# A change to a kernel

A Trainium2 kernel in Tile for eight cores. Each change is traced through the code before it is run; then its result is given, and at the end why.

## The inputs

From the reference program:

~~~python
kernel_name = 'mk_adaln_d2_jaxref_r8_30acf8'
~~~

The reference program's inputs, by name, type and shape, before any split over the cores:

~~~text
L0_attn_x: bfloat16 [4, 512, 256]
L0_attn_Wq: bfloat16 [256, 256]
L0_attn_Wk: bfloat16 [256, 256]
L0_attn_Wv: bfloat16 [256, 256]
L0_attn_Wo: bfloat16 [256, 256]
L0_attn_bo: bfloat16 [256]
L0_ffn_w_gate: bfloat16 [1024, 256]
L0_ffn_w_up: bfloat16 [1024, 256]
L0_ffn_w_down: bfloat16 [256, 1024]
L0_c: bfloat16 [4, 256]
L0_wmod: bfloat16 [256, 1536]
L1_attn_Wq: bfloat16 [1024, 256]
L1_attn_Wkv: bfloat16 [2048, 256]
L1_attn_q_scale: bfloat16 [128]
L1_attn_k_scale: bfloat16 [128]
L1_attn_Wg: bfloat16 [8, 256]
L1_attn_bg: bfloat16 [8]
L1_attn_Wo: bfloat16 [256, 1024]
L1_ffn_router_w: bfloat16 [8, 256]
L1_ffn_gate_up_proj: bfloat16 [8, 256, 1024]
L1_ffn_down_proj: bfloat16 [8, 512, 256]
L1_ffn_shared_gate_w: bfloat16 [256, 512]
L1_ffn_shared_up_w: bfloat16 [256, 512]
L1_ffn_shared_down_w: bfloat16 [512, 256]
L1_c: bfloat16 [4, 256]
L1_wmod: bfloat16 [256, 1536]
~~~

## The kernel

This version passes the check below. Parts that the changes do not touch are left out, as marked.

~~~python
from contextlib import ExitStack
import numpy as np
import ml_dtypes
from concourse import bass, mybir
from concourse.libnrt import (
    PhysicalAddress,
    get_dma_mask_from_physical,
    logical_to_physical_core_id,
)
from concourse.kernels.custom_comms.operand import DstId, remote_transfer
from concourse.kernels.custom_comms.mesh import tile_mesh_allgather_device
BF = mybir.dt.bfloat16
F32 = mybir.dt.float32
F32R = mybir.dt.float32r
HF = mybir.dt.float16
AF = mybir.ActivationFunctionType
ALU = mybir.AluOpType
AX = mybir.AxisListType
ET = mybir.EngineType
NEG = -1e30
I32 = mybir.dt.int32
GROUPS = [list(range(8))]
ENGINES = [ET.PE, ET.DVE, ET.Activation, ET.Pool, ET.SP]
CAP = 64
def input_shard_spec():
    ab = ("core_a", "core_b")
    return {
        "L0_attn_x": (ab, None, None),
        "L0_c": (ab, None),
        "L1_c": (ab, None),
        "L0_attn_Wq": (None, "hbm"),
        "L0_attn_Wk": (None, "hbm"),
        "L0_attn_Wv": (None, "hbm"),
    }
def _split3(v):
    bf = ml_dtypes.bfloat16
    v = v.astype(np.float32)
    a = v.astype(bf)
    r = v - a.astype(np.float32)
    b = r.astype(bf)
    c = (r - b.astype(np.float32)).astype(bf)
    return a, b, c
def _const_tables():
    bf = ml_dtypes.bfloat16
# ... lines 45 to 58 left out
    for par in range(2):
# ... lines 60 to 65 left out
        tab_b[par, 24, 0:512] = 1
    return tab_a.astype(bf), tab_b
def _moe_table():
    bf = ml_dtypes.bfloat16
    t = np.zeros((128, 648), bf)
    t[:, 0:512] = np.broadcast_to(np.arange(512).astype(np.float16).view(bf), (128, 512))
    t[:, 512:520] = np.broadcast_to((CAP * np.arange(8)).astype(bf), (128, 8))
    i = np.arange(128)
    t[:, 520:648] = (i[:, None] < i[None, :]).astype(bf)
    return t
def kernel(tc, ins, outs):
    nc = tc.nc
# ... lines 78 to 92 left out
    ):
        pools = {}
        def bank(nm, shape=(128, 512), dt=F32, tag="b"):
            return pools[tag].tile(list(shape), dt, name=nm, tag=tag)
        mid = bank
        stack = ExitStack()
        def phase(nm, **bufs):
            stack.close()
            for tag, n in bufs.items():
                pools[tag] = stack.enter_context(tc.psum_pool(name="p" + tag + nm, bufs=n))
        phase("a", b=2, t=1, o=1, f=2)
        x4 = S.tile([128, 4, 256], BF, name="x4", tag="tg2a")
# ... lines 105 to 109 left out
        c2 = S.tile([128, 2, 2], BF, name="c2")
        nc.scalar.dma_start(out=c2[:, 0, :], in_=ins["L0_c"][0, :].rearrange("(p t) -> p t", t=2))
        nc.scalar.dma_start(out=c2[:, 1, :], in_=ins["L1_c"][0, :].rearrange("(p t) -> p t", t=2))
        idall = S.tile([128, 134], F32, name="id32")
        id32 = idall[:, 0:128]
        wm0a = S.tile([128, 2, 512], BF, name="wm0a")
        wm0b = S.tile([128, 2, 1024], BF, name="wm0b", tag="tgva")
        wm1 = S.tile([128, 2, 1536], BF, name="wm1", tag="tg12a")
        def wm(L, t, m):
            if L:
                return wm1[:, t, 256 * m : 256 * m + 256]
            if m < 2:
                return wm0a[:, t, 256 * m : 256 * m + 256]
            return wm0b[:, t, 256 * m - 512 : 256 * m - 256]
        wm0 = ins["L0_wmod"][:, :].rearrange("(p t) f -> p t f", t=2)
        nc.sync.dma_start(out=wm0a[:], in_=wm0[:, :, 0:512])
        wqkv = S.tile([128, 3, 2, 128], BF, name="wqkv")
# ... lines 127 to 129 left out
        cb = S.tile([32, 1152], BF, name="cb", tag="tg3b")
        nc.sync.dma_start(out=cb[:], in_=cb_d[bass.ds(par, 1), :, :].rearrange("o p f -> p (o f)"))
        ca = S.tile([128, 896], BF, name="ca")
        nc.sync.dma_start(out=ca[:], in_=ca_d[bass.ds(par, 1), :, :].rearrange("o p f -> p (o f)"))
        nc.sync.dma_start(out=wm0b[:], in_=wm0[:, :, 512:1536])
        wo0 = S.tile([128, 2, 256], BF, name="wo0")
        nc.sync.dma_start(out=wo0[:], in_=ins["L0_attn_Wo"][:, :].rearrange("(s p) f -> p s f", s=2))
        bo = S.tile([128, 256], BF, name="bo")
        nc.sync.dma_start(out=bo[:], in_=ins["L0_attn_bo"][:].unsqueeze(0).to_broadcast([128, 256]))
        xw = S.tile([128, 3, 256], BF, name="xw")
# ... lines 140 to 144 left out
        gu_n = S.tile([128, 2, 4, 2, 256], BF, name="gu_n", tag="tg8a")
        for i, nm in enumerate(("L0_ffn_w_gate", "L0_ffn_w_up")):
            nc.sync.dma_start(out=gu_n[:, i], in_=ins[nm][:, :].rearrange("(k p t) d -> p k t d", p=128, t=2))
        wd_n = S.tile([128, 2, 1024], BF, name="wd_n", tag="tg4a")
        nc.sync.dma_start(out=wd_n[:], in_=ins["L0_ffn_w_down"][:, :].rearrange("(t p) h -> p t h", p=128))
        qkv_n = S.tile([128, 24, 256], BF, name="qkv_n", tag="tg12b")
        nc.sync.dma_start(out=qkv_n[:, 0:8], in_=ins["L1_attn_Wq"][:, :].rearrange("(h p) d -> p h d", p=128))
        nc.sync.dma_start(out=qkv_n[:, 8:24], in_=ins["L1_attn_Wkv"][:, :].rearrange("(h p) d -> p h d", p=128))
        wo_n = S.tile([128, 2, 1024], BF, name="wo_n", tag="tg4b")
        nc.sync.dma_start(out=wo_n[:], in_=ins["L1_attn_Wo"][:, :].rearrange("(t p) m -> p t m", p=128))
        rg_n = S.tile([16, 256], BF, name="rg_n")
        nc.sync.dma_start(out=rg_n[0:8, :], in_=ins["L1_attn_Wg"][:, :])
        nc.sync.dma_start(out=rg_n[8:16, :], in_=ins["L1_ffn_router_w"][:, :])
        bg = S.tile([128, 8], BF, name="bg")
        nc.sync.dma_start(out=bg[:], in_=ins["L1_attn_bg"][:].unsqueeze(0).to_broadcast([128, 8]))
        qks = S.tile([128, 2], BF, name="qks")
# ... lines 161 to 163 left out
        cm = S.tile([128, 648], BF, name="cm")
# ... lines 165 to 170 left out
        def load_expert(e):
            nc.sync.dma_start(
                out=egl[e // 6][:, e % 6], in_=ins["L1_ffn_gate_up_proj"][e].rearrange("(p t) f -> p t f", t=2)
            )
            nc.sync.dma_start(
                out=edl[e // 4][:, e % 4], in_=ins["L1_ffn_down_proj"][e].rearrange("(j p) f -> p j f", p=128)
            )
        egl[0] = S.tile([128, 6, 2, 1024], BF, name="egu0")
        edl[0] = S.tile([128, 4, 4, 256], BF, name="edn0")
# ... lines 180 to 185 left out
        mhalf = S.tile([128, 8], F32, name="mhalf")
        nc.vector.memset(mhalf[:], -0.5)
        mone = S.tile([128, 4], F32, name="mone")
        nc.gpsimd.memset(mone[:], -1.0)
        ones_b = S.tile([128, 128], BF, name="ones_b")
        nc.vector.memset(ones_b[:], 1.0)
        ones_r = S.tile([128, 2], F32R, name="ones_r")
        nc.vector.memset(ones_r[:].bitcast(F32), 1.0)
        modc, gat, rgat, scol = [None, None], [None, None], [None, None], [None, None]
        def silu_col(L):
            th = S.tile([128, 2], F32, name=f"th{L}")
            nc.scalar.activation(th[:], c2[:, L, :], AF.Tanh, scale=0.5)
            sc = S.tile([128, 2], F32, name=f"sc{L}")
            nc.vector.scalar_tensor_tensor(sc[:], th[:], 1.0, c2[:, L, :], ALU.add, ALU.mult)
            scb = S.tile([128, 2], HF, name=f"scb{L}")
            nc.vector.tensor_scalar(scb[:], sc[:], 0.5, None, ALU.mult)
            scol[L] = scb
        def modulation(L, m0, m1):
# ... lines 204 to 216 left out
            def evac():
                nc.vector.tensor_copy(mc[:, m0:m1].rearrange("p a b -> p (a b)"), pc[:, 0 : 2 * n])
                for m in range(m0, m1):
                    if m in (1, 4):
                        eng = nc.vector if m1 == 2 else nc.gpsimd
                        eng.tensor_scalar(mc[:, m, :], mc[:, m, :], 1.0, None, ALU.add)
                if m1 == 6 and L == 0:
                    gate_cols(L)
            return evac
        gmt = [None, None]
        def gate_cols(L):
            g = modc[L][:].rearrange("p (a b) c -> p a b c", b=3)[:, :, 2, :]
            gm = S.tile([128, 2, 2, 2], F32, name=f"gm{L}")
            gmt[L] = gm
            hi = S.tile([128, 2, 2], F32, name=f"ghi{L}")
            lo = S.tile([128, 2, 2], F32, name=f"glo{L}")
            sg = S.tile([128, 2, 2], F32, name=f"gsgn{L}")
            P = nc.gpsimd
# ... lines 235 to 243 left out
            gd = nc.dram_tensor(f"gate_rows{L}", [4, 256], F32)
# ... lines 245 to 248 left out
            gt = S.tile([128, 2, 2, 256], F32, name=f"gt{L}")
# ... lines 250 to 254 left out
        for L in range(2):
            modc[L] = S.tile([128, 6, 2], F32, name=f"mc{L}")
        def rsqrt(out, x, nm, shape):
            t1 = S.tile(shape, F32, name=nm + "t1")
            t2 = S.tile(shape, F32, name=nm + "t2")
            V = nc.vector
            steps = [
                lambda: V.tensor_scalar(out.bitcast(I32), x.bitcast(I32), -0.5, float(0x5F3759DF), ALU.mult, ALU.add)
            ]
            for _ in range(2):
                steps.append(lambda: V.scalar_tensor_tensor(t1[:], out, -0.5, out, ALU.mult, ALU.mult))
                steps.append(lambda: V.tensor_tensor(t2[:], t1[:], x, ALU.mult))
                steps.append(lambda: V.scalar_tensor_tensor(out, t2[:], 1.5, out, ALU.add, ALU.mult))
            return steps
        def layernorm_T(nm, tiles, emit, cols, pair=False, wide=False, after_stats=None, before_emit=None):
            n = len(tiles)
            st = S.tile([128, n, 6], F32, name=nm + "st")
            mv = S.tile([128, n, 2], F32, name=nm + "mv")
# ... lines 273 to 279 left out
            ve = S.tile([128, n], F32, name=nm + "ve")
            nc.vector.tensor_scalar(ve[:], mv[:, :, 1], 1e-5, None, ALU.add)
            rs = S.tile([128, n], F32, name=nm + "rs")
            nc.gpsimd.tensor_tensor(rs[:], ve[:], mhalf[:, 0:n], ALU.pow)
            nmr = S.tile([128, n], F32, name=nm + "nmr")
# ... lines 285 to 290 left out
            for i, (ap, P) in enumerate(tiles):
                xn = R.tile([128, 256], BF if pair else F32, name=nm + "xn", tag="xn", bufs=3)
# ... lines 293 to 316 left out
        def mod_dve(out, src, mc, s_i, c_i, two):
            nc.vector.tensor_scalar(
                out, src, mc[:, c_i, two : two + 1], mc[:, s_i, two : two + 1], ALU.mult, ALU.add
            )
        def mod_act(out, src, mc, s_i, c_i, two):
            nc.scalar.activation(
                out, src, AF.Identity, bias=mc[:, s_i, two : two + 1], scale=mc[:, c_i, two : two + 1]
            )
        def mod_into(hT, mc, s_i, c_i):
            def emit(two, src):
                n = src.shape[-1]
                (mod_dve, mod_act)[two](hT[:, two, 0:n], src, mc, s_i, c_i, two)
            return emit
        hT = S.tile([128, 2, 2, 512], BF, name="hT", tag="tg_woT")
        h32 = [None, None]
        def emit_a0(two, src):
            h32[two] = R.tile([128, 512], F32, name="h32", tag="r2k", bufs=6)
            if two == 0:
                mod_dve(h32[0][:], src, modc[0], 0, 1, two)
                return
            mod_act(h32[1][:], src, modc[0], 0, 1, two)
            nc.scalar.copy(hT[:, 0, 0, :], h32[0][:])
            nc.vector.tensor_copy(hT[:, 0, 1, :], h32[1][:])
            nc.vector.tensor_tensor(hT[:, 1, 0, :], h32[0][:], hT[:, 0, 0, :], ALU.subtract)
            nc.gpsimd.tensor_tensor(hT[:, 1, 1, :], h32[1][:], hT[:, 0, 1, :], ALU.subtract)
            silu_col(1)
        wz = S.tile([128, 512], BF, name="wz")
        nc.vector.memset(wz[:], 0.0)
        def warm_pe(n, tag="b"):
            pwm = bank("pwm", tag=tag)
            for k in range(n):
                nc.tensor.matmul(pwm[:], ones_b[:], wz[:], start=True, stop=True, skip_group_check=True)
        wpad = S.tile([128, 2, 2, 8, 64], BF, name="wpad", tag="tg2c")
# ... lines 350 to 353 left out
        def a0_after():
            silu_col(0)
            for qk in range(2):
                for two in range(2):
                    src = wqkv[:, qk, two, :].rearrange("p (l d) -> p l d", d=16)
                    nc.scalar.activation(
                        wpad[:, qk, two, :, 0:48].rearrange("p l (r d) -> p l r d", d=16),
                        src.unsqueeze(2).to_broadcast([128, 8, 3, 16]), AF.Copy, scale=1.0 if qk else 0.25,
                    )
        def a0_before():
            modulation(0, 0, 2)()
# ... lines 365 to 368 left out
        QK = S.tile([128, 4, 2, 512], BF, name="QK", tag="tgQK")
        warm_pe(5)
        def proj_pair(p):
# ... lines 372 to 384 left out
            for qk in (1, 0):
                hi = R.tile([128, 512], BF, name="hi", tag="hi", bufs=2)
# ... lines 387 to 390 left out
        vhl = S.tile([128, 4, 8, 33], BF, name="vhl", tag="tgsgu")
        nc.gpsimd.memset(vhl[:, :, :, 32:33], 1.0)
        def proj_v():
            pv_ = bank("pv", (128, 4, 128), tag="f")
            for t in range(4):
                for two in range(2):
                    for hl in range(2):
                        nc.tensor.matmul(
                            pv_[:, t, :], hT[:, hl, two, 128 * t : 128 * t + 128], wqkv[:, 2, two, :],
                            start=(two == 0 and hl == 0), stop=(two == 1 and hl == 1),
                        )
            pvv = pv_[:].rearrange("p t (l d) -> p t l d", d=16)
            nc.scalar.copy(vhl[:, :, :, 0:16], pvv)
            nc.vector.tensor_tensor(vhl[:, :, :, 16:32], pvv, vhl[:, :, :, 0:16], ALU.subtract)
        fill = []
        pools["ftag"] = "f"
        def pair_T(nm, blocks, n):
            out = S.tile([128, n, 2, 128], BF, name=nm, tag="tg_" + nm)
            def group(b0):
                m = min(4, n - b0)
                pt = bank("ptw", (128, 4, 2, 128), BF, tag=pools["ftag"])
                for b in range(m):
                    src = blocks[b0 + b].rearrange("p (q u) -> p q u", u=2)
                    for two in range(2):
                        nc.tensor.transpose(pt[:, b, two, :], src[:, :, two], idb)
                copy = nc.scalar.copy
                return lambda: copy(out[:, b0 : b0 + m], pt[:, 0:m])
            for b0 in range(0, n, 4):
                fill.append(lambda b0=b0: group(b0))
            return out
        guT = pair_T("guT", [gu_n[:, i, k, t, :] for i in range(2) for k in range(4) for t in range(2)], 16)
        wdT = pair_T("wdT", [wd_n[:, t, 256 * k : 256 * k + 256] for k in range(4) for t in range(2)], 8)
        early, fill = fill, []
        qkvT = pair_T("qkvT", [qkv_n[:, h, :] for h in range(24)], 24)
        woT = S.tile([128, 8, 256], BF, name="woT", tag="tg_woT")
        def wo_fill(t):
            pt = bank("ptwo", (128, 8, 128), BF, tag=pools["ftag"])
            for h in range(8):
                nc.tensor.transpose(pt[:, h, :], wo_n[:, t, 128 * h : 128 * h + 128], idb)
            return lambda: nc.scalar.copy(woT[:, :, 128 * t : 128 * t + 128], pt[:])
        fill.append(lambda: wo_fill(0))
        fill.append(lambda: wo_fill(1))
        rgT = S.tile([128, 16, 2], BF, name="rgT")
        def rg_fill():
            prg = bank("prg", (128, 16), tag="f")
            nc.tensor.transpose(prg[:, 0:16], rg_n[:, :].bitcast(F32), id32[0:16, 0:16])
            return lambda: nc.vector.tensor_copy(rgT[:].rearrange("p a b -> p (a b)").bitcast(F32), prg[:, 0:16])
        late, g = fill, early
        fill = [lambda: modulation(0, 2, 6)] + g + [lambda: modulation(1, 0, 6), rg_fill]
        ctxp = S.tile([128, 576, 2], BF, name="ctxp")
# ... lines 441 to 444 left out
        def stage_scores(u):
# ... lines 446 to 462 left out
            nm = R.tile([128, 4], F32, name="nm", tag="nm", bufs=3)
            nc.vector.tensor_reduce(nm[:, 0:nh], ps[:, :, 0:n], AX.X, ALU.max, negate=True)
            st_nm[u] = nm
            st_p[u] = R.tile([128, 1024], HF, name="P", tag="r2k", bufs=6)
            return ps
        def stage_exp(u, ps):
            qt, hl = units[u]
            n = 128 * (qt + 1)
            for i in range(len(hl)):
                nc.scalar.activation(
                    st_p[u][:, n * i : n * i + n], ps[:, i, 0:n], AF.Exp, bias=st_nm[u][:, i : i + 1]
                )
        def stage_transpose(u):
            qt, hl = units[u]
            nb = (qt + 1) * len(hl)
            pt = pools["t"].tile([128, 8, 128], HF, name="pt", tag="t")
            pT = R.tile([128, 8, 128], HF, name="pTa", tag="r2k", bufs=6)
            for b in range(nb):
                nc.tensor.transpose(pt[:, b, :], st_p[u][:, 128 * b : 128 * b + 128], idh)
            nc.vector.tensor_copy(pT[:, 0:nb], pt[:, 0:nb])
            st_pt[u] = pT
        def stage_pv(u):
# ... lines 485 to 487 left out
            if first:
                st_po[qt] = pools["o"].tile([128, 8, 33], F32, name="po", tag="o")
# ... lines 490 to 496 left out
            if 7 not in hl:
                return []
            cx = R.tile([128, 8, 16], F32, name="cx", tag="cx")
            def divide():
                ri = R.tile([128, 8], F32, name="ri", tag="ri")
                nc.vector.reciprocal(ri[:], po[:, :, 32])
                ct = R.tile([128, 8, 32], F32, name="ct", tag="ct")
                nc.vector.tensor_tensor(
                    ct[:], po[:, :, 0:32], ri[:].unsqueeze(2).to_broadcast([128, 8, 32]), ALU.mult
                )
                nc.vector.tensor_tensor(cx[:], ct[:, :, 0:16], ct[:, :, 16:32], ALU.add)
            c0 = 64 + 128 * qt
            pcx = []
            def turn():
                pcx.append(bank("pcx", (128, 128), tag="f"))
                nc.tensor.transpose(pcx[0][:], cx[:].rearrange("p a b -> p (a b)"), id32)
            def store():
                nc.scalar.copy(ctxp[:, c0 : c0 + 128, 0], pcx[0][:])
                nc.vector.tensor_tensor(
                    ctxp[:, c0 : c0 + 128, 1], pcx[0][:], ctxp[:, c0 : c0 + 128, 0], ALU.subtract
                )
            divide()
            return [turn, store]
        TT = [(0, 128, 64), (1, 128, 192), (2, 64, 0)]
        x1 = S.tile([128, 3, 256], F32, name="x1", tag="tgx1")
        tmpx = S.tile([128, 256], F32, name="tmpx", tag="tgbog")
        xb = S.tile([128, 3, 256], F32, name="xb", tag="tg3")
        def add_base(psum_ap, base_ap, P):
            nc.tensor.matmul(psum_ap, id32[0:P, 0:P], base_ap, start=True, stop=False, skip_group_check=True)
# ... lines 526 to 572 left out
        junk = S.tile([128, 4], F32, name="junk")
        nc.scalar.activation(junk[0:64, 0:1], mhalf[0:64, 0:1], AF.Silu)
        ctxr = S.tile([128, 2, 320, 2], BF, name="ctxr")
# ... lines 576 to 618 left out
        x1g = S.tile([128, 3, 256], F32, name="x1g", tag="tg3")
# ... lines 620 to 625 left out
        sgu = S.tile([128, 2, 2, 512], BF, name="sgu", tag="tgsgu")
        nc.sync.dma_start(out=sgu[:, 0], in_=ins["L1_ffn_shared_gate_w"][:, :].rearrange("(p t) f -> p t f", t=2))
        nc.sync.dma_start(out=sgu[:, 1], in_=ins["L1_ffn_shared_up_w"][:, :].rearrange("(p t) f -> p t f", t=2))
        sdn = S.tile([128, 4, 256], BF, name="sdn", tag="tg2a")
        nc.sync.dma_start(out=sdn[:], in_=ins["L1_ffn_shared_down_w"][:, :].rearrange("(j p) f -> p j f", p=128))
        egl[1] = S.tile([128, 2, 2, 1024], BF, name="egu1", tag="tgQK")
        edl[1] = S.tile([128, 4, 4, 256], BF, name="edn1", tag="tg8a")
        for e in range(4, 8):
            load_expert(e)
        COLS = [0, 128, 256]
        h2T = S.tile([128, 2, 320], BF, name="h2T")
        def base_f0():
            for i, P, _ in TT:
                nc.tensor.matmul(
                    pyl[i][0:P, :], id32[0:P, 0:P], x1g[0:P, i, :], start=(i != 1), stop=False, skip_group_check=True
                )
        layernorm_T("f0", [(x1[0:P, i, :], P) for i, P, _ in TT], mod_into(h2T, modc[0], 3, 4), COLS, pair=True, after_stats=lambda: warm_pe(2), before_emit=base_f0)
        gT = S.tile([128, 8, 320], BF, name="gT", tag="tg5a")
        for j in range(8):
# ... lines 645 to 651 left out
            si = R.tile([128, 320], BF, name="si", tag="si", bufs=2)
# ... lines 653 to 655 left out
        x2 = S.tile([128, 3, 256], F32, name="x2", tag="tg3b")
# ... lines 657 to 669 left out
        h3T = S.tile([128, 2, 384], HF, name="h3T", tag="tg2c")
# ... lines 671 to 673 left out
        x2g = S.tile([128, 2, 256], F32, name="x2g", tag="tgx1")
        for i in range(2):
            nc.gpsimd.tensor_tensor(x2g[:, i, :], x2[:, i, :], rgat[1][:, 0, :], ALU.mult)
        qT = S.tile([128, 8, 256], HF, name="qT", tag="tg4a")
        kT = S.tile([128, 8, 384], HF, name="kT", tag="tg12a")
        sqk = S.tile([128, 1], F32, name="sqk")
        nc.gpsimd.tensor_tensor(sqk[:], qks[:, 0:1], qks[:, 1:2], ALU.mult)
        ksq = S.tile([128, 3, 8, 128], F32, name="ksq", tag="tg12b")
        nk01 = S.tile([128, 2, 8], F32, name="nk01")
        rk01 = S.tile([128, 2, 8], F32, name="rk01")
        nk2 = S.tile([128, 8], F32, name="nk2")
        rk2 = S.tile([128, 8], F32, name="rk2")
        nq = S.tile([128, 2, 8], F32, name="nq")
        rq8 = S.tile([128, 2, 8], F32, name="rq8")
        va = S.tile([128, 3, 8, 128], HF, name="va", tag="tgva")
        def project(nm, w0, kt, hb):
            pk = bank(nm)
            for two in range(2):
                nc.tensor.matmul(
                    pk[:],
                    h3T[:, two, 128 * kt : 128 * kt + 128],
                    qkvT[:, w0 + 4 * hb : w0 + 4 + 4 * hb, two, :],
                    start=(two == 0), stop=(two == 1),
                )
            return pk[:].rearrange("p (h d) -> p h d", d=128)
        pkl = {0: [], 1: [], 2: []}
        def k_square(kt, hbs=(0, 1)):
            P = 64 if kt == 2 else 128
            for hb in hbs:
                pkl[kt].append(project("pk", 8, kt, hb))
                sl = ksq[0:P, kt, 4 * hb : 4 * hb + 4]
                nc.scalar.activation(sl, pkl[kt][hb][0:P], AF.Square)
        def k_sums(kt):
            P = 64 if kt == 2 else 128
            for hb in range(2):
                sl = ksq[0:P, kt, 4 * hb : 4 * hb + 4]
                if kt < 2:
                    nc.vector.tensor_reduce(nk01[:, kt, 4 * hb : 4 * hb + 4], sl, AX.X, ALU.add)
                else:
                    nc.vector.tensor_reduce(nk2[0:P, 4 * hb : 4 * hb + 4], sl, AX.X, ALU.add)
        def k_normal(kt):
            P = 64 if kt == 2 else 128
            kn = R.tile([128, 8, 128], HF, name="kn", tag="r2k", bufs=6)
            pt = []
            def half(hb):
                r = rk01[:, kt, 4 * hb : 4 * hb + 4] if kt < 2 else rk2[0:P, 4 * hb : 4 * hb + 4]
                nc.vector.tensor_tensor(
                    kn[0:P, 4 * hb : 4 * hb + 4], pkl[kt][hb][0:P],
                    r.unsqueeze(2).to_broadcast([P, 4, 128]), ALU.mult,
                )
                if not pt:
                    pt.append(bank("ptk", (128, 8, 128), HF))
                for h in range(4 * hb, 4 * hb + 4):
                    nc.tensor.transpose(pt[0][:, h, 0:P], kn[0:P, h, :], idh[0:P, 0:P])
                hs_ = slice(4 * hb, 4 * hb + 4)
                nc.scalar.copy(kT[:, hs_, 128 * kt : 128 * kt + P], pt[0][:, hs_, 0:P])
            return [lambda: half(0), lambda: half(1)]
        def v_tile(kt, hbs=(0, 1)):
            for hb in hbs:
                nc.scalar.copy(va[:, kt, 4 * hb : 4 * hb + 4], project("pvb", 16, kt, hb))
        pssl = []
        def q_pair(h0):
# ... lines 736 to 742 left out
            sq = R.tile([128, 2, 256], F32R, name="sq", tag="r2k", bufs=6)
            nc.scalar.activation(sq[:], pq[:], AF.Square)
            dst = qT[:, h0 : h0 + 2, :]
            if h0 >= 4:
                nc.scalar.activation(dst, pq[:], AF.Copy, scale=sqk[:, 0:1])
                return sq, None
            return sq, lambda: nc.vector.tensor_scalar(dst, pq[:], sqk[:, 0:1], None, ALU.mult)
        def q_sums(h0, sq):
            if not pssl:
                pssl.append(bank("pss", (128, 2, 8, 2)))
            for h2 in range(2):
                for i in range(2):
                    nc.tensor.matmul(
                        pssl[0][:, i, h0 + h2, :], sq[:, h2, 128 * i : 128 * i + 128], ones_r[:],
                        start=True, stop=True, skip_group_check=True,
                    )
        def interleave(a, b):
            a, b = list(a), list(b)
            while a or b:
                for z in (a, b):
                    if z:
                        z.pop(0)()
        V = nc.vector
# ... lines 766 to 800 left out
        gsig = S.tile([128, 2, 8], F32, name="gsig")
        def out_gates():
            pgt = mid("pgt", (128, 2, 8))
            for i in range(2):
                for two in range(2):
                    nc.tensor.matmul(
                        pgt[:, i, :], h3T[:, two, 64 + 128 * i : 192 + 128 * i], rgT[:, 0:8, two],
                        start=(two == 0), stop=(two == 1), skip_group_check=True,
                    )
            gz = S.tile([128, 2, 8], F32, name="gz")
            nc.vector.tensor_tensor(gz[:], pgt[:], bg[:].unsqueeze(1).to_broadcast([128, 2, 8]), ALU.add)
            nc.scalar.activation(gsig[:], gz[:], AF.Tanh, scale=0.5)
            nc.vector.tensor_scalar(gsig[:], gsig[:], 1.0, 0.5, ALU.add, ALU.mult)
        x3 = S.tile([128, 2, 256], F32, name="x3", tag="tg3")
        asum = S.tile([128, 2, 8], F32, name="asum")
        pa, oT, st_pt1 = [None, None], [None, None], {}
        for i in range(2):
            pa[i] = R.tile([128, 8, 256], HF, name="pa", tag="pT", bufs=2)
            nc.gpsimd.memset(pa[i][:, :, 192:256], 0.0)
        def a_scores(u):
# ... lines 821 to 832 left out
            nm = R.tile([128, 2], F32, name="nm1", tag="nm1", bufs=3)
            nc.vector.tensor_reduce(nm[:], ps[:], AX.X, ALU.max, negate=True)
            nb = R.tile([128, 2], F32, name="nb1", tag="nb1", bufs=3)
            nc.vector.tensor_tensor(nb[:], nm[:], rq8[:, i, h0 : h0 + 2], ALU.mult)
            return ps, nb
        def a_exp(u, ps, nb):
            i, hp = divmod(u, 4)
            h0 = 2 * hp
            for hq in range(2):
                nc.scalar.activation(
                    pa[i][:, h0 + hq, 0:192], ps[:, hq, :], AF.Exp,
                    bias=nb[:, hq : hq + 1], scale=rq8[:, i, h0 + hq : h0 + hq + 1],
                    accum_out=asum[:, i, h0 + hq : h0 + hq + 1],
                )
        def a_norm(u):
            i, hp = divmod(u, 4)
            h0 = 2 * hp
            rr = R.tile([128, 2], F32, name="rr1", tag="rr1", bufs=3)
            nc.vector.reciprocal(rr[:], asum[:, i, h0 : h0 + 2])
            nc.vector.tensor_tensor(rr[:], rr[:], gsig[:, i, h0 : h0 + 2], ALU.mult)
            for hq in range(2):
                dst = pa[i][:, h0 + hq, 0:192]
                eng = nc.vector if hq or u > 5 or u < 2 else nc.gpsimd
                eng.tensor_scalar(dst, dst, rr[:, hq : hq + 1], None, ALU.mult)
        def a_transpose(u):
            i, hp = divmod(u, 4)
            pt = bank("pt1", (128, 2, 2, 128), HF)
            for hq in range(2):
                for ch in range(2):
                    nc.tensor.transpose(
                        pt[:, hq, ch, :], pa[i][:, 2 * hp + hq, 128 * ch : 128 * ch + 128], idh
                    )
            pT = R.tile([128, 2, 2, 128], HF, name="pT1", tag="r2k", bufs=6)
            nc.vector.tensor_copy(pT[:], pt[:])
            st_pt1[u] = pT
        pyl = []
        def a_out(u):
            i, hp = divmod(u, 4)
            for h in (2 * hp, 2 * hp + 1):
                nc.tensor.matmul(
                    pyl[i][:], oT[i][:, h, :], woT[:, h, :], start=False, stop=(h == 7), skip_group_check=True
                )
            if hp == 3:
                nc.vector.tensor_tensor(x3[:, i, :], pyl[i][:], gat[1][:, 0, :], ALU.mult)
        def a_pv(u):
            i, hp = divmod(u, 4)
            pT = st_pt1[u]
            if hp == 0:
                oT[i] = R.tile([128, 8, 128], HF, name="oT", tag="r2k", bufs=6)
                pyl.append(bank("py3", (128, 256)))
                add_base(pyl[i][:], x2g[:, i, :], 128)
            po = bank("po1", (128, 2, 128))
            for hq in range(2):
                for ch in range(2):
                    nc.tensor.matmul(
                        po[:, hq, :], va[:, i + ch, 2 * hp + hq, :], pT[:, hq, ch, :],
                        start=(hq == 0 and ch == 0), stop=(ch == 1), skip_group_check=True,
                    )
            nc.scalar.copy(oT[i][:, 2 * hp : 2 * hp + 2, :], po[:])
        st_a = {0: a_scores(0)}
        out_gates()
        rt32 = S.tile([128, 2, 8], F32, name="rt32")
        nc.gpsimd.tensor_copy(rt32[:], rgT[:, 8:16, :].rearrange("p e u -> p u e"))
        hs2 = S.tile([128, 2, 4, 128], BF, name="hs2", tag="tgx1")
        xe2 = S.tile([128, 2, 8, 2, 128], HF, name="xe2", tag="tg_guT")
        he2 = S.tile([128, 6, 8, 128], BF, name="he2", tag="tg12b")
        ob = S.tile([128, 2, 256], BF, name="ob", tag="tgbog")
        x3g = S.tile([128, 2, 256], F32, name="x3g", tag="tgx3g")
        allo = S.tile([128, 2, 8, 256], BF, name="allo", tag="tg_qkvT")
        ov = outs[0][:, :, :].rearrange("b s f -> (b s) f").rearrange("(r t p) f -> t p r f", p=128, t=2)
        h4l, hF, rt = {}, {}, {}
        ln = {}
        def norm_a(i):
            st = S.tile([128, 6], F32, name=f"f1st{i}")
            mv = S.tile([128, 2], F32, name=f"f1mv{i}")
            ve = S.tile([128, 1], F32, name=f"f1ve{i}")
            rs = S.tile([128, 1], F32, name=f"f1rs{i}")
            nc.vector.bn_stats(st[:], x3[:, i, :])
            nc.vector.bn_aggr(mv[:], st[:])
            nc.vector.tensor_scalar(ve[:], mv[:, 1:2], 1e-5, None, ALU.add)
            nc.gpsimd.tensor_tensor(rs[:], ve[:], mhalf[:, 0:1], ALU.pow)
            ln[i] = mv, rs
        def norm_x(i):
            mv, rs = ln[i]
            xn = R.tile([128, 256], F32, name="f1xn", tag="xn", bufs=3)
            nc.vector.tensor_scalar(xn[:], x3[:, i, :], mv[:, 0:1], rs[:, 0:1], ALU.subtract, ALU.mult)
            ln[i] = xn
        def norm_t(i):
            xn = ln[i]
            h4T = S.tile([128, 2, 128], HF, name=f"h4T{i}")
            h4F = S.tile([128, 2, 128], F32, name=f"h4F{i}")
            h4l[i], hF[i] = h4T, h4F
            xv = xn[:].rearrange("p (q u) -> p q u", u=2)
            pts = [bank("f1pt", (128, 128)) for _ in range(2)]
            for two in range(2):
                nc.tensor.transpose(pts[two][:], xv[:, :, two], id32)
            mod_dve(h4F[:, 0, :], pts[0][:], modc[1], 3, 4, 0)
            mod_act(h4F[:, 1, :], pts[1][:], modc[1], 3, 4, 1)
            nc.gpsimd.tensor_copy(h4T[:, 0, :], h4F[:, 0, :])
        def norm_c(i):
            nc.scalar.copy(h4l[i][:, 1, :], hF[i][:, 1, :])
            nc.gpsimd.tensor_tensor(x3g[:, i, :], x3[:, i, :], rgat[1][:, 1, :], ALU.mult)
        def router(i):
            h4T, h4F = h4l[i], hF[i]
            plg = mid("plg", (128, 8))
            for two in range(2):
                nc.tensor.matmul(plg[:], h4F[:, two, :], rt32[:, two, :], start=(two == 0), stop=(two == 1))
            lg = plg
            mx = S.tile([128, 1], F32, name=f"mx{i}")
            nc.vector.tensor_reduce(mx[:], lg[:], AX.X, ALU.max)
            sgm = S.tile([128, 1], F32, name=f"sgm{i}")
            nc.scalar.activation(sgm[:], mx[:], AF.Tanh, scale=0.5)
            eq = S.tile([128, 8], F32, name=f"eq{i}")
            nc.vector.tensor_scalar(eq[:], lg[:], mx[:, 0:1], None, ALU.is_equal)
            cum = S.tile([128, 8], F32, name=f"cum{i}")
            nc.vector.tensor_tensor_scan(cum[:], eq[:], eq[:], 0.0, ALU.add, ALU.bypass)
            oh = S.tile([128, 8], BF, name=f"oh{i}")
            nc.vector.scalar_tensor_tensor(oh[:], cum[:], 1.0, eq[:], ALU.is_le, ALU.mult)
            sg = S.tile([128, 1], F32, name=f"sg{i}")
            nc.vector.tensor_scalar(sg[:], sgm[:], 1.0, 0.5, ALU.add, ALU.mult)
            rt[i] = oh, sg
        hs, pym = {}, {}
        def shared_pair(i, jj):
            h4T = h4l[i]
            hs[i] = hs2[:, i]
            pgs = mid("pgs", (128, 2, 2, 128))
            for j in range(2):
                f0 = 128 * (2 * jj + j)
                for g in range(2):
                    for two in range(2):
                        nc.tensor.matmul(
                            pgs[:, j, g, :], sgu[:, g, two, f0 : f0 + 128], h4T[:, two, :],
                            start=(two == 0), stop=(two == 1), skip_group_check=True,
                        )
            si = R.tile([128, 2, 128], BF, name="sis", tag="sis", bufs=2)
            nc.scalar.activation(si[:], pgs[:, :, 0, :], AF.Silu)
            return [lambda: nc.vector.tensor_tensor(hs[i][:, 2 * jj : 2 * jj + 2, :], pgs[:, :, 1, :], si[:], ALU.mult)]
        def base(i):
            pym[i] = mid("py4", (128, 256))
            add_base(pym[i][:], x3g[:, i, :], 128)
        def shared_down(i, py=None):
            for j in range(4):
                nc.tensor.matmul(
                    (py or pym[i])[:], hs[i][:, j, :], sdn[:, j, :], start=False, stop=False, skip_group_check=True
                )
        xf = [xe2[:, i].rearrange("p e t c -> p (e t c)") for i in range(2)]
        xs_l = [f[:, 0:1024].rearrange("p (t c) -> p t c", t=2) for f in xf]
        pm_l = [f[:, 1024:1536] for f in xf]
        pmT_l = [f[:, 1536:2048].rearrange("p (c t) -> p c t", c=4) for f in xf]
        he_l = [he2[:, 2 * a : 2 * a + 2].rearrange("p a e t -> p (a e t)").rearrange("p (j c) -> p j c", j=4) for a in range(2)]
        y_l = [he2[:, 4 + a].rearrange("p e t -> p (e t)").bitcast(HF).rearrange("p (c f) -> p c f", c=4) for a in range(2)]
        hm, slot = {}, {}
        counts = S.tile([1, 1], I32, name="counts")
        pcl = []
        def token_major(i):
            pt = bank("pth", (128, 2, 128), HF)
            for two in range(2):
                nc.tensor.transpose(pt[:, two, :], h4l[i][:, two, :], idh)
            hm[i] = S.tile([128, 2, 128], HF, name=f"hm{i}")
            nc.scalar.copy(hm[i][:], pt[:])
        def slots(i):
            oh, sg = rt[i]
            pp = bank("pps", (128, 8))
            nc.tensor.matmul(pp[:], idb, base_slot, start=True, stop=False, skip_group_check=True)
            nc.tensor.matmul(pp[:], earlier, oh[:], start=False, stop=True, skip_group_check=True)
            vv = S.tile([128, 8], F32, name=f"vv{i}")
            v = S.tile([128, 1], F32, name=f"v{i}")
            nc.vector.scalar_tensor_tensor(vv[:], pp[:], 1.0, oh[:], ALU.mult, ALU.mult, accum_out=v[:])
            nc.vector.tensor_scalar(pm_l[i], iota, v[:, 0:1], sg[:, 0:1], ALU.is_equal, ALU.mult)
            v16 = S.tile([128, 1], HF, name=f"v16{i}")
            nc.gpsimd.tensor_copy(v16[:], v[:])
            slot[i] = v16
        def count_max():
            pc = bank("pcn", (1, 2, 8))
            for i in range(2):
                nc.tensor.matmul(pc[:, i, :], ones_b[:, 0:1], rt[i][0][:], start=True, stop=True, skip_group_check=True)
            nc.vector.tensor_reduce(counts[:], pc[:].rearrange("p i e -> p (i e)"), AX.X, ALU.max)
        def dispatch(i):
            px = [bank("px", (128, 512)) for _ in range(2)]
            for two in range(2):
                nc.tensor.matmul(px[two][:], hm[i][:, two, :], pm_l[i], start=True, stop=True)
            nc.scalar.copy(xs_l[i][:, 0, :], px[0][:])
            nc.vector.tensor_copy(xs_l[i][:, 1, :], px[1][:])
        def combiner(i):
            pv = bank("pvs", (128, 128))
            nc.tensor.matmul(pv[:], slot[i][:, 0:1].to_broadcast([128, 128]), idh, start=True, stop=True)
            vb = S.tile([128, 128], HF, name=f"vb{i}")
            nc.scalar.copy(vb[:], pv[:])
            for c in range(4):
                nc.gpsimd.tensor_scalar(pmT_l[i][:, c, :], vb[:], slot_p[:, c : c + 1], None, ALU.is_equal)
        def main(i, between={}):
            xs, he, y16 = xs_l[i], he_l[i], y_l[i]
            yb, y2_of = {}, {}
            def unit(k):
                eh, j = divmod(k, 4)
                pge = bank("pge", (128, 2, 4, 64))
                for e4 in range(4):
                    e = 4 * eh + e4
                    for g in range(2):
                        f0 = 512 * g + 128 * j
                        for two in range(2):
                            nc.tensor.matmul(
                                pge[:, g, e4, :], egl[e // 6][:, e % 6, two, f0 : f0 + 128],
                                xs[:, two, 64 * e : 64 * e + 64],
                                start=(two == 0), stop=(two == 1), skip_group_check=True,
                            )
                si = R.tile([128, 4, 64], BF, name="sie", tag="si", bufs=2)
                nc.scalar.activation(si[:], pge[:, 0], AF.Silu)
                nc.vector.tensor_tensor(
                    he[:, j, 256 * eh : 256 * eh + 256].rearrange("p (e c) -> p e c", e=4), pge[:, 1], si[:], ALU.mult
                )
            def down_unit(k):
                eh, j = divmod(k, 4)
                last = i == 1 and eh == 1
                if j == 0:
                    if last:
                        yb[eh] = [bank("yb", (128, 256))[:] for _ in range(2)]
                    else:
                        y2 = bank("yb", (128, 2, 256))
                        y2_of[eh] = y2
                        yb[eh] = [y2[:, 0, :], y2[:, 1, :]]
                for c in range(2):
                    for h in range(2):
                        e = 4 * eh + 2 * c + h
                        nc.tensor.matmul(
                            yb[eh][c][64 * h : 64 * h + 64, :], he[:, j, 64 * e : 64 * e + 64],
                            edl[e // 4][:, e % 4, j, :],
                            start=(j == 0 and (c == 0 or last)), stop=(j == 3), skip_group_check=True,
                        )
                    if j == 3 and last:
                        (nc.scalar.copy, nc.vector.tensor_copy)[c](y16[:, 2 * eh + c], yb[eh][c])
                if j == 3 and not last:
                    nc.scalar.copy(y16[:, 2 * eh : 2 * eh + 2], y2_of[eh][:])
            def combine(eh):
                for c in range(2):
                    nc.tensor.matmul(
                        pym[i][:], pmT_l[i][:, 2 * eh + c, :], y16[:, 2 * eh + c, :],
                        start=False, stop=(eh == 1 and c == 1), skip_group_check=True,
                    )
            for k in range(8):
                unit(k)
                if k in between:
                    between[k]()
                if k == 5:
                    for d in range(4):
                        down_unit(d)
            if i:
                combine(0)
            for d in range(4, 8):
                down_unit(d)
            def finish():
                if not i:
                    combine(0)
                combine(1)
                nc.vector.tensor_tensor(ob[:, i, :], pym[i][:], gat[1][:, 1, :], ALU.mult)
            return finish
        def gather(i):
            tile_mesh_allgather_device(
                tc, allo[:, i], ob[:, i, :], "R p f -> S p R f", replica_groups=GROUPS, stream=f"out{i}"
            )
            nc.sync.dma_start(out=ov[i], in_=allo[:, i])
        def every_expert(i, b, pth):
            oh, sg = rt[i]
            xe, eyes = xe2[:, i], he2[:, 2 + i]
            oh32 = S.tile([128, 8], F32, name=f"oh32{i}")
            nc.vector.tensor_copy(oh32[:], oh[:])
            sg16 = S.tile([128, 1], HF, name=f"sg16{i}")
            nc.vector.tensor_copy(sg16[:], sg[:])
            psc = b[3][:, 0:128]
            nc.tensor.matmul(psc, sg16[:, 0:1].to_broadcast([128, 128]), idh, start=True, stop=True)
            xs = S.tile([128, 2, 128], HF, name=f"xs{i}")
            nc.vector.tensor_tensor(xs[:], psc.unsqueeze(1).to_broadcast([128, 2, 128]), h4l[i][:], ALU.mult)
            nc.vector.tensor_tensor(
                eyes, idb.unsqueeze(1).to_broadcast([128, 8, 128]), oh[:].unsqueeze(2).to_broadcast([128, 8, 128]), ALU.mult
            )
            for q in range(2):
                e4 = slice(4 * q, 4 * q + 4)
                nc.tensor.matmul(b[0][:], ones_b[:], eyes[:, e4, :], start=True, stop=True)
                for two in range(2):
                    nc.vector.tensor_tensor(
                        xe[:, e4, two, :], xs[:, two, :].unsqueeze(1).to_broadcast([128, 4, 128]),
                        b[0][:].rearrange("p (e t) -> p e t", e=4), ALU.mult,
                    )
            for e in range(8):
                for two in range(2):
                    for g in range(2):
                        nc.tensor.matmul(
                            b[1 + g][:], xe[:, e, two, :], egl[e // 6][:, e % 6, two, 512 * g : 512 * g + 512],
                            start=(e == 0 and two == 0), stop=(e == 7 and two == 1), skip_group_check=True,
                        )
            si = R.tile([128, 512], BF, name="sid", tag="r2k", bufs=6)
            nc.scalar.activation(si[:], b[1][:], AF.Silu)
            hr = R.tile([128, 512], BF, name="hrd", tag="r2k", bufs=6)
            nc.vector.tensor_tensor(hr[:], b[2][:], si[:], ALU.mult)
            for j in range(4):
                nc.tensor.transpose(pth[:, j, :], hr[:, 128 * j : 128 * j + 128], idb)
            hT_ = R.tile([128, 4, 128], BF, name="hTd", tag="r2k", bufs=6)
            nc.vector.tensor_copy(hT_[:], pth[:])
            acc = R.tile([128, 256], F32, name="accd", tag="xn", bufs=3)
            for p in range(4):
                for j in range(4):
                    nc.tensor.matmul(
                        b[p][:], hT_[:, j, :], edl[p // 2][:, 2 * (p % 2) : 2 * (p % 2) + 2, j, :],
                        start=(j == 0), stop=(j == 3), skip_group_check=True,
                    )
                for c in range(2):
                    e, src = 2 * p + c, b[p][:, 256 * c : 256 * c + 256]
                    if e == 0:
                        nc.vector.tensor_scalar(acc[:], src, oh32[:, 0:1], None, ALU.mult)
                    else:
                        nc.vector.scalar_tensor_tensor(acc[:], src, oh32[:, e : e + 1], acc[:], ALU.mult, ALU.add)
            nc.tensor.matmul(pym[i][:], id32, acc[:], start=False, stop=False, skip_group_check=True)
        def instead():
            b = [bank(f"pd{k}") for k in range(4)]
            pth = bank("phd", (128, 4, 128), BF)
            for i in range(2):
                every_expert(i, b, pth)
            nc.vector.memset(y_l[0], 0.0)
            nc.vector.memset(xs_l[1], 0.0)
        for u in range(9):
            if u == 3:
                for f in k_normal(2):
                    f()
            if u + 1 < 8:
                st_a[u + 1] = a_scores(u + 1)
            if u < 8:
                a_exp(u, *st_a[u])
            if u == 0:
                k_square(2)
                v_tile(1)
            if u == 1:
                k_sums(2)
                nc.gpsimd.tensor_scalar(nk2[0:64], nk2[0:64], 1e-24, None, ALU.max)
                nc.gpsimd.tensor_tensor(rk2[0:64], nk2[0:64], mhalf[0:64], ALU.pow)
            if u == 3:
                v_tile(2)
            if 0 <= u - 1 < 8:
                a_norm(u - 1)
            if u == 8:
                nc.scalar.activation(junk[:, 2:3], mhalf[:, 0:1], AF.Silu)
            if 0 <= u - 2 < 8:
                a_transpose(u - 2)
            if 0 <= u - 3 < 8:
                a_pv(u - 3)
            if 0 <= u - 4 < 8:
                a_out(u - 4)
            if u == 7:
                norm_a(0)
        warm_pe(2)
        norm_x(0)
        a_transpose(7)
        warm_pe(1)
        norm_t(0)
        a_pv(6)
        a_out(5)
        a_pv(7)
        router(0)
        norm_c(0)
        a_out(6)
        a_out(7)
        slots(0)
        token_major(0)
        norm_a(1)
        todo0 = shared_pair(0, 1)
        dispatch(0)
        todo0 += shared_pair(0, 0)
        norm_x(1)
        def step0():
            norm_t(1)
            norm_c(1)
        def step1():
            combiner(0)
        def step2():
            base(0)
        def step3():
            router(1)
            token_major(1)
        def step4():
            pass
        def step5():
            slots(1)
            count_max()
            for f in todo0:
                f()
        todo1 = []
        def step6():
            dispatch(1)
            todo1.extend(shared_pair(1, 0) + shared_pair(1, 1))
        def step7():
            shared_down(0)
            combiner(1)
            base(1)
            for f in todo1:
                f()
        def finish_0():
            finish0()
            gather(0)
        finish0 = main(0, {0: step0, 1: step1, 2: step2, 3: step3, 4: step4, 5: step5, 6: step6, 7: step7})
        most = nc.values_load(
            counts[0:1, 0:1], engines=ENGINES, min_val=0, max_val=128,
            skip_runtime_bounds_check_because="a count of at most 128 tokens",
        )
        with tc.If(most > CAP):
            instead()
        finish1 = main(1, {0: finish_0})
        shared_down(1)
        finish1()
        gather(1)
        man.close()
        stack.close()
~~~

## The check

Each version is built for the chip and then run in the instruction-level simulator with its race detector on. The run must end, and the outputs must be finite and agree with the reference within bounds. A version can fail by a data race, a semaphore race, a deadlock, NaN or inf, wrong values, a read of memory that it has not written, or a refusal by the build. The simulator fills memory that was never written with NaN and refuses most reads of bytes that still belong to an earlier tile. Tile gives a tile its slot at its first write; tiles of one tag take their slots in the order in which the code first writes them, while other ready work may be reordered; a deadlock over slots is found when the kernel is built.

## Change 1, to the kernel above

~~~diff
--- before.py
+++ after.py
@@ -1076,16 +1076,17 @@
                 if k == 5:
                     for d in range(4):
                         down_unit(d)
-            if i:
-                combine(0)
-            for d in range(4, 8):
-                down_unit(d)
+            def downs():
+                if i:
+                    combine(0)
+                for d in range(4, 8):
+                    down_unit(d)
             def finish():
                 if not i:
                     combine(0)
                 combine(1)
                 nc.vector.tensor_tensor(ob[:, i, :], pym[i][:], gat[1][:, 1, :], ALU.mult)
-            return finish
+            return downs, finish
         def gather(i):
             tile_mesh_allgather_device(
                 tc, allo[:, i], ob[:, i, :], "R p f -> S p R f", replica_groups=GROUPS, stream=f"out{i}"
@@ -1147,7 +1148,8 @@
             pth = bank("phd", (128, 4, 128), BF)
             for i in range(2):
                 every_expert(i, b, pth)
-            nc.vector.memset(y_l[0], 0.0)
+            nc.vector.memset(y_l[0][:, 0:2], 0.0)
+            nc.vector.memset(he_l[0][:, :, 256:512], 0.0)
             nc.vector.memset(xs_l[1], 0.0)
         for u in range(9):
             if u == 3:
@@ -1222,19 +1224,21 @@
             shared_down(0)
             combiner(1)
             base(1)
-            for f in todo1:
-                f()
-        def finish_0():
-            finish0()
-            gather(0)
-        finish0 = main(0, {0: step0, 1: step1, 2: step2, 3: step3, 4: step4, 5: step5, 6: step6, 7: step7})
+        downs0, finish0 = main(0, {0: step0, 1: step1, 2: step2, 3: step3, 4: step4, 5: step5, 6: step6, 7: step7})
         most = nc.values_load(
             counts[0:1, 0:1], engines=ENGINES, min_val=0, max_val=128,
             skip_runtime_bounds_check_because="a count of at most 128 tokens",
         )
         with tc.If(most > CAP):
             instead()
-        finish1 = main(1, {0: finish_0})
+        downs0()
+        def fin0():
+            finish0()
+            gather(0)
+            for f in todo1:
+                f()
+        downs1, finish1 = main(1, {0: fin0})
+        downs1()
         shared_down(1)
         finish1()
         gather(1)
~~~

### Trace

**Step 1. The hunks in order.**
- `main`: `combine(0)` for i = 1 and down units 4..7 move into a closure `downs`. `main` now returns `downs, finish`. This touches the `yb` banks (tag "b"), `y16`, `pym`.
- `instead`: the memset of `y_l[0]` shrinks to chunks 0:2, and a memset of `he_l[0][:, :, 256:512]` is added (VectorE, SBUF, BF).
- `step7`: `for f in todo1: f()` is removed. It holds two VectorE multiplies that read two `pgs` banks and two `sis` tiles and write `hs2[:, 1]`.
- Tail: `downs0()` runs after the `If`. `fin0` runs `finish0`, `gather(0)` and then the `todo1` multiplies, after `unit(0)` of `main(1)`. `downs1()` follows `main(1)`.

**Step 2. Do the split memsets still give zero for group 0 when `most > CAP`?** `he_l[0]` is `he2[:, 0:2]` viewed as `[128, 4, 512]`, so columns 256:512 are experts 4..7 for all four j. `down_unit(4..7)` has eh = 1 and e = 4..7, and reads `he[:, j, 64 * e : 64 * e + 64]`, which is columns 256..511. All of these are zeroed, so `y2` is 0 and the copy writes 0 into `y16[:, 2:4]`. Chunks 0:2 were written by down units 0..3 at k == 5, before the `If`, and are then zeroed by the memset. The product with `pmT_l[0]`, which `every_expert(0)` overwrites through `xe2[:, 0]` with finite products, stays 0. `eyes = he2[:, 2 + i]` occupies indices 2 and 3, which is `he_l[1]`, so it does not meet the new memset. The memset itself is an ordinary SBUF write by VectorE. The values hold.

**Step 3. Closures and late names.** `downs` captures `i`, `combine` and `down_unit` of its own `main` call, so `downs0` has i = 0 and `downs1` has i = 1. Order for i = 1: units 0..7 (down units 0..3 at k = 5), then `combine(0)`, down units 4..7, `shared_down(1)`, and `finish1` with `combine(1)`. `combine` has `stop` at eh = 1, c = 1, still last on `pym[1]`. For i = 0, `downs0` precedes `finish0`, so `y16[:, 2:4]` is written before `combine(1)` reads it. Nothing is used before its writer.

**Step 4. `hs2[:, 1]` against its reader.** The multiplies now run in `fin0`, in trip k = 0 of `main(1)`. The reader is `shared_down(1)`, after `downs1()`. Writer before reader, and Tile places the semaphores. Within `instead` nothing reads `hs2`. The `sis` tiles have `bufs=2`: the two from `shared_pair(0, ...)` are read in `step5`, and the two from `step6` are the last, so that tag is not exceeded.

**Step 5. How long do the `pgs` banks live now?** `mid = bank`, with default tag "b". `pgs` is `(128, 2, 2, 128)` F32, which is 512 × 4 = 2048 bytes: one whole bank. In `step6`, `todo1.extend(shared_pair(1, 0) + shared_pair(1, 1))` writes two of them. The reader of `pgs[:, :, 0, :]` is the Silu at once; the reader of `pgs[:, :, 1, :]` is the deferred lambda. Before the change that ran in `step7`, ahead of the `If`. After it, the lambda is traced inside `fin0`, after `with tc.If(most > CAP)`. A tile is released only after all of its accessors, so both banks belong to `pgs` across the whole conditional.

**Step 6. Banks live at the `If`.** `pym[0]` is written in `step2` and read in `finish0`; `pym[1]` is written in `step7` and read at the end. That is 2. The two `pgs` make 4. The `pge` of units 0..7 are consumed by the Silu and the multiply of each unit. The `yb` of down units 0..3 is copied out at j == 3, and the one for eh = 1 is now first written in `downs0`, after the conditional. The `px` banks of `dispatch(1)` are copied out, and the bank of `count_max` is read by its reduce. So 4 remain held.

**Step 7. Banks wanted within the `If`.** `b = [bank(f"pd{k}") for k in range(4)]` and `pth = bank("phd", ...)`, all tag "b". First writes for i = 0: `b[3]` (`psc`), `b[0]`, then `b[1]` and `b[2]`, then `pth` by the transposes of `hr`. After `pth`, the loop `for p in range(4)` writes `b[0]`..`b[3]` again, and trip i = 1 reuses all five. So no `pd` can be released before `pth` needs a slot: 5 at once.

Sum: 4 held + 5 = 9. The Trainium skill's PSUM page gives 8 banks of 2 KiB per partition, and PSUM tiles are padded to one bank. The `phase` call that sets `bufs` for tag "b" here is not printed, but no setting can exceed 8. Before the change the sum was 2 + 5 = 7, which fits.

**Step 8. Can anything inside the block free a bank?** The accessors inside write `pym[i]` and read the five tiles. `pym` is needed later, and the `pgs` releases wait for multiplies traced after the block. The contents of an `If` are scheduled as a discrete unit and may not be interleaved with instructions outside, so the multiply cannot be slipped in between `b[2]` and `pth`. The fifth tile waits for a release that waits for work after the block: a cycle over slots.

**Step 9. Could the multiply be taken before the block starts?** Its inputs `pgs` and `si` are ready after `step6`, and no data edge ties it to the `If`, so reordering of ready work past the whole block would free both banks. The printed lines do not show that work moves across a conditional. In program order the multiply also follows `downs0()`, `unit(0)` and `finish0`. This is the one escape, and it rests on unseen scheduler behaviour.

**Step 10. Remaining places.** In `main(1)`, the banks are `pym` × 2, `pgs` × 2, `pge` and the `yb` of `downs0`: 6, which fits. In `unit(6)`/`step6`, they are `pym[0]`, `pge`, `px` × 2 and `pgs` × 2: also 6. `gather(0)` still follows `finish0`, with the same stream names and order. No bank is shared by two live tiles, so no new PSUM conflict arises.

**Step 11. Weighing.** Values, closures and SBUF aliases hold. The fault is the lifetime of the two `pgs` banks: nine are wanted where eight exist, with the ninth needed inside an atomic block whose releasing work lies behind it. The forecast is that the build finds a deadlock over the slots of tag "b". The doubt left is whether the two multiplies may be scheduled ahead of the conditional.

Verdict before the run: it deadlocks (chance of passing: 17 in 100).

### Result

The version deadlocked.

~~~text
concourse.bass_interp.DeadlockException: Deadlock detected!
Tile pd3_2600 (needed by I-2596, BassTileConditionalBlock from kernel.py::1232) is waiting for a slot of tag 'b' of pool 'pbb' (bufs=8); only 4 of that tag's slots are held (by pgs_2533, pgs_2544, py4_2392, py4_2587), but this control-flow block can't start until as many are free as its body uses.
If the tiles on a line above must be live at the same time, raise bufs= for their tag or give some of them another tag.
Core 0, ins I-2770, InstMatmult from kernel.py::1057 deadlocked waiting for instruction I-2767, InstMemset from kernel.py::1152 to complete in instruction I-2770
Core 0, ins I-2770, InstMatmult from kernel.py::1057 deadlocked waiting for instruction I-2596, BassTileConditionalBlock from kernel.py::1232 to start in instruction I-2770
Core 0, ins I-2770, InstMatmult from kernel.py::1057 deadlocked waiting for instruction I-2652, InstMatmult from kernel.py::1129 to start in instruction I-2770
Core 0, ins I-2771, InstMatmult from kernel.py::1057 deadlocked waiting for instruction I-2767, InstMemset from kernel.py::1152 to complete in instruction I-2771
Core 0, ins I-2771, InstMatmult from kernel.py::1057 deadlocked waiting for instruction I-2652, InstMatmult from kernel.py::1129 to start in instruction I-2771
Core 0, ins I-2771, InstMatmult from kernel.py::1057 deadlocked waiting for instruction I-2770, InstMatmult from kernel.py::1057 to start in instruction I-2771
Core 0, ins I-2772, InstMatmult from kernel.py::1057 deadlocked waiting for instruction I-2771, InstMatmult from kernel.py::1057 to start in instruction I-2772
Core 0, ins I-2772, InstMatmult from kernel.py::1057 deadlocked waiting for instruction I-2
~~~

## Trying a fix

Steps 5 to 7 found this fault: pgs_2533 and pgs_2544, beside py4_2392 and py4_2587, are the four held banks of tag 'b' (bufs=8). pd3_2600 belongs to the five that conditional block I-2596 must find free before it starts. The print is cut off after that.

~~~diff
--- before.py
+++ after.py
@@ -1225,4 +1225,6 @@
             combiner(1)
             base(1)
+            for f in todo1:
+                f()
         downs0, finish0 = main(0, {0: step0, 1: step1, 2: step2, 3: step3, 4: step4, 5: step5, 6: step6, 7: step7})
         most = nc.values_load(
@@ -1236,6 +1238,4 @@
             finish0()
             gather(0)
-            for f in todo1:
-                f()
         downs1, finish1 = main(1, {0: fin0})
         downs1()
~~~

The two multiplies are again the last readers of the pgs banks before the conditional, so only the two py4 banks stay held: 2 + 5 = 7 of 8. The down units 4..7 remain behind the block, where their yb bank is first written, and the split memsets still zero their inputs. No tile is added. The remaining risk is a fault in the moved down units that the deadlock hid; their order and zeroed columns check out. Chance of passing: 90 in 100.

The patched version passed the check.

The pass confirms that the build now places every slot and that the values agree. It does not show whether any input took the `most > CAP` arm, and the patched version was not run on a chip. The patch cures the fault and keeps the later `downs0()` and the split memsets. It gives up only the deferral of the two `todo1` multiplies. Running them after `main(0)` returns, before `nc.values_load`, would be the same program order, since `step7` is the last thing that `main(0)` runs.

## Why change 1 failed

The rule comes from the message: a control-flow block "can't start until as many are free as its body uses". Banks whose last readers are scheduled behind the block therefore count against it, whether or not the arm is taken. Before the change, `step7` ran the last readers of both `pgs` tiles ahead of `with tc.If(most > CAP)`, which left 6 slots free for the 5 that `instead` uses.

On a chip. The build stops while the instructions are being ordered, so no program exists and nothing reaches a chip.

The trace in hindsight. Steps 5 to 7 decided it, and they hold.

Step 8 is false in detail: "The fifth tile waits for a release". The block does not start at all, because fewer slots are free than its body uses. Step 11 repeats the slip where it has the ninth bank needed inside the block. The tile named is the first of tag 'b' that the body writes, through `psc = b[3][:, 0:128]`.

The result settles two doubts. Step 7 left the pool's `bufs` open because the `phase` call is not printed; it is 8. Step 9 asked whether the multiplies might be taken ahead of the conditional; they were not, and the message does not say why. Steps 2 and 3 concern lines that the patched version keeps; the reordering that step 4 accepts is taken back.

To carry over. When the last use of a pool tile is moved from before a Tile `If` to after it, count the tag's slots held across the block plus the further slots its body uses against `bufs`, even if the arm is rarely taken.
